# A change to a kernel

A Trainium2 kernel in raw Bass. Each change is traced through the code before it is run; then its result is given, and at the end why.

## The inputs

From the reference program:

~~~python
kernel_name = 'mk_xattn_ffn_d1_seqx_r8_73a04c'
~~~

The reference program's inputs, by name, type and shape:

~~~text
x: float32 [4, 256, 256]
ctx_2048: float32 [4, 64, 256]
L0_ffn_w_gate: float32 [1024, 256]
L0_ffn_w_up: float32 [1024, 256]
L0_ffn_w_down: float32 [256, 1024]
L0_ffn_ln_weight: float32 [1024]
~~~

## The kernel

This version passes the check below. Parts that the changes do not touch are left out, as marked.

~~~python
from contextlib import ExitStack
import concourse.bass as bass
from concourse import mybir
ALU = mybir.AluOpType
ACT = mybir.ActivationFunctionType
# ... lines 6 to 11 stand in the diff
LN_EPS = 1e-5
RMS_EPS = 1e-6
QUANT_EPS = 1e-5
# ... lines 15 to 20 stand in the diff
    SK = ctx_kv.shape[1]
    I = w_gate.shape[0]
    HD = D // HEADS
    SCALE = float(HD) ** -0.5
    T = B * S // P
    PAIRS = B // 2
    NLN = T - PAIRS
    HH = D // P
    HPH = HEADS // HH
    G = P // 32
    C = I // P
    HV = HD + 1
    assert (B, S, SK, D, T, HH, G, C) == (4, 256, 64, 256, 8, 2, 4, 8) and SK * HH == P
# ... lines 34 to 42 stand in the diff
        def sem(name):
# ... lines 44 to 50 stand in the diff
        w_t = [sb(f"w_t{m}", [P, HH, I] if m < DOWN else [P, C, D], BF16) for m in range(3)]
        lnw = sb("lnw", [P, I])
        absum = sb("absum", [P, 6])
        wmean = sb("wmean", [P, 3])
        wscale = sb("wscale", [P, 3])
# ... lines 56 to 61 stand in the diff
        parity = sb("parity", [P, 2])
        masked = sb("masked", [P, SK])
        mval = sb("mval", [P, 1])
# ... lines 65 to 71 stand in the diff
        p_t = sb("p_t", [P, G, PAIRS * HH, P])
        rden = sb("rden", [P, PAIRS, HEADS])
        att = sb("att", [P, PAIRS, D])
        st6 = sb("st6", [P, T + PAIRS, 6])
        mv = sb("mv", [P, T + PAIRS, 2])
        vpe = sb("vpe", [P, T + PAIRS])
# ... lines 78 to 95 stand in the diff
        hmax = sb("hmax", [P, T])
        floor_h = sb("floor_h", [P, T])
        den2 = sb("den2", [P, T, 2])
        rec2 = sb("rec2", [P, T, 2])
# ... lines 100 to 108 stand in the diff
        s_xp = sem("s_xp")
        s_w = [sem(f"s_w{k}") for k in range(6)]
        s_lnw = sem("s_lnw")
        s_out = sem("s_out")
        const0 = sem("const0")
        const_pe = sem("const_pe")
        const_head = sem("const_head")
        const_pow = sem("const_pow")
# ... lines 117 to 131 stand in the diff
        kbd_ready = sem("kbd_ready")
        qt_ready = sem("qt_ready")
        score_ready = sem("score_ready")
        negmax_ready = sem("negmax_ready")
        centred = sem("centred")
# ... lines 137 to 151 stand in the diff
        silu_ready = sem("silu_ready")
# ... lines 153 to 156 left out
        rms_step = sem("rms_step")
# ... lines 158 to 165 stand in the diff
        def filled(eng, name):
# ... lines 167 to 183 stand in the diff
            for par in range(2):
                sp.dma_start(ctxs[SK * par:SK * (par + 1), :, :], ctx_kv.rearrange("b k d -> k b d")).then_inc(s_ctx, 16)
            sp.dma_start(xs[:, 0:B, :], x[:, 0:P, :].rearrange("b p d -> p b d")).then_inc(s_xf, 16)
            def load_weight(m, k):
# ... lines 188 to 194 left out
                sp.dma_start(dst, src).then_inc(s_w[2 * m + k], 16)
            load_weight(GATE, 0)
            load_weight(GATE, 1)
            load_weight(UP, 0)
            load_weight(UP, 1)
# ... lines 200 to 208 stand in the diff
                if t < B:
                    sp.dma_start(out[t, 0:P, :], xs[:, t, :]).then_inc(s_out, 16)
                    n_out += 1
                else:
                    row, pr = (128, t - 4) if t < NLN else (192, t - 6)
                    for q in range(2):
                        sp.dma_start(out[2 * pr + q, row:row + 64, :], xs[64 * q:64 * q + 64, t, :]).then_inc(s_out, 16)
# ... lines 216 to 218 left out
        def _(pool):
            steps = [0]
            def link(ins):
                steps[0] += 1
                ins.then_inc(const0, 1)
                pool.wait_ge(const0, steps[0])
            pool.memset(avg[:, :], 0.5 / SK).then_inc(const_pe, 1)
            link(pool.memset(ident[:, :], 0.0))
            pool.affine_select(out=ident[:, :], in_=ident[:, :], compare_op=ALU.not_equal, fill=1.0, base=0,
                               pattern=[[-1, P]], channel_multiplier=1).then_inc(const_pe, 1)
            link(pool.memset(headsel[:, :], SCALE))
            link(pool.affine_select(out=headsel[:, :], in_=headsel[:, :], compare_op=ALU.is_ge, fill=0.0, base=0,
                                    pattern=[[-HD, HPH]], channel_multiplier=1))
            pool.affine_select(out=headsel[:, :], in_=headsel[:, :], compare_op=ALU.is_ge, fill=0.0, base=HD - 1,
                               pattern=[[HD, HPH]], channel_multiplier=-1).then_inc(const_head, 1)
# ... lines 234 to 239 stand in the diff
                                   ALU.mult, ALU.add).then_inc(vpe_ready, 1)
# ... lines 241 to 306 stand in the diff
            for k in range(T):
                pool.wait_ge(us_ready, k + 1)
                if k >= 3:
                    pool.wait_ge(hr_ready, k - 2)
                pool.tensor_tensor(hw[:, k % 3, :], us[:, k % 3, :], lnw[:, :], ALU.mult).then_inc(hw_ready, 1)
                pool.wait_ge(sq_ready, k + 1)
                pool.tensor_scalar(msq[:, k:k + 1], sumsq[:, k:k + 1], 1.0 / I, RMS_EPS,
                                   ALU.mult, ALU.add).then_inc(rms_step, 1)
                pool.wait_ge(rms_step, k + 1)
                pool.tensor_tensor(den2[:, k, 1:2], msq[:, k:k + 1], half[:, 0:1], ALU.pow).then_inc(rms_ready, 1)
# ... lines 317 to 357 stand in the diff
                               ACT.Exp).then_inc(exp_ready, 1)
            def p_out(i):
# ... lines 360 to 417 stand in the diff
            steps = [0]
            def link(ins):
                steps[0] += 1
                ins.then_inc(chain, 1)
                dve.wait_ge(chain, steps[0])
            stats = [0]
            def row_stats(i, rows):
                dve.bn_stats(st6[:, i, :], rows).then_inc(st_ready, 1)
# ... lines 426 to 437 stand in the diff
                dve.tensor_scalar(qn[:, pr, :], xs[:, 6 + pr, :], mv[:, pr, 0:1], rstd[:, pr:pr + 1],
                                  ALU.subtract, ALU.mult).then_inc(qn_ready, 1)
            def soften(i):
                shape = [P, 2 * B, SK]
                s3 = score_ps[i].rearrange("p (g k) -> p g k", k=SK)
                dve.wait_ge(score_ready, i + 1)
                dve.wait_ge(const_mask, 2)
                link(dve.copy_predicated(s3, masked[:, :].bitcast(U32).rearrange("p (a k) -> p a k", a=1).broadcast_to(shape),
                                         mval[:, :].rearrange("p (a b) -> p a b", a=1).broadcast_to(shape)))
                dve.tensor_reduce(negmax[:, i, :], s3, AX.X, ALU.max, negate=True).then_inc(negmax_ready, 1)
            def weight_scale(m):
                filled(dve, f"mean{m}")
                dve.tensor_scalar(wmean[:, m:m + 1], bank(f"mean{m}")[:, 0:1], QUANT_EPS, None,
# ... lines 451 to 456 stand in the diff
                if m < DOWN:
                    dst = w_t[m][:, :, I // 2 * k:I // 2 * (k + 1)]
# ... lines 459 to 485 stand in the diff
                r = slice(a, a + n)
                dve.wait_ge(wsc_ready, 4)
# ... lines 488 to 497 stand in the diff
                link(dve.reciprocal(rden[:, pr, :], pv[:, :, HD]))
                dve.tensor_tensor(att[:, pr, :].rearrange("p (h v) -> p h v", v=HD), pv[:, :, 0:HD],
                                  rden[:, pr, :].rearrange("p (h a) -> p h a", a=1).broadcast_to([P, HEADS, HD]),
                                  ALU.mult).then_inc(yq_ready, 1)
                dve.wait_ge(yq_ready, 2 * pr + 1)
# ... lines 503 to 537 stand in the diff
                    if k >= 3:
                        dve.wait_ge(sq_ready, k - 2)
                        dve.wait_ge(hw_ready, k - 2)
# ... lines 541 to 559 stand in the diff
                    dve.tensor_reduce(hmax[:, t:t + 1], hw[:, t % 3, :], AX.X, ALU.max,
                                      apply_absolute_value=True).then_inc(hmax_ready, 1)
                    dve.wait_ge(rms_ready, 2 * t + 2)
                    dve.wait_ge(hmax_ready, t + 1)
# ... lines 564 to 583 stand in the diff
                                             ALU.mult, ALU.add).then_inc(o_ready, 1)
        @block.tensor
        def _(pe):
# ... lines 587 to 599 stand in the diff
                    g = HH * b + h
# ... lines 601 to 606 stand in the diff
                for h in range(HH):
# ... lines 608 to 613 stand in the diff
                    for h in range(HH):
# ... lines 615 to 621 left out
                last.then_inc(score_ready, 1)
            def centre(i):
                pe.wait_ge(negmax_ready, i + 1)
# ... lines 625 to 634 stand in the diff
                last.then_inc(ring_full, 1)
            def p_fill(i):
                dst = begin(f"p{i}")
                pe.wait_ge(exp_ready, i + 1)
                for g in range(PAIRS * HH):
                    last = pe.transpose(dst[:, P * g:P * (g + 1)], probs[:, i, g, :], ident[:, :])
                last.then_inc(ring_full, 1)
            def w_fill(m, k):
                dst = begin(f"w{m}{k}")[:, :].bitcast(BF16)
                pe.wait_ge(wt_ready, 2 * m + k + 1 if m < DOWN else 2 * m + 2)
                for j in range(C):
                    if m < DOWN:
                        at = D * (C // 2 * k + j % 4) + P * (j // 4)
                    else:
# ... lines 649 to 659 stand in the diff
                    for h in range(HH):
                        for q in range(2):
                            j = G * h + i
                            last = pe.matmul(acc_ps[pr][64 * q:64 * q + 64, 2 * HV * j:2 * HV * (j + 1)],
                                             p_t[:, i, HH * pr + h, 64 * q:64 * q + 64],
                                             v_bd[:, 2 * pr + q, j, :, :].rearrange("p r v -> p (r v)"),
                                             start=True, stop=True)
# ... lines 667 to 676 stand in the diff
                    for j in range(2):
                        last = pe.matmul(ps[:, 512 * j:512 * (j + 1)], n_xt[:, t, h, :],
                                         w_t[m][:, h, 512 * j:512 * (j + 1)], start=(h == 0), stop=(h == HH - 1))
                last.then_inc(done, 1)
# ... lines 681 to 745 stand in the diff
    import numpy as _np
# ... lines 747 to 762 left out
~~~

## The check

Each version is built for the chip and then run in the instruction-level simulator with its race detector on. The run must end, and the outputs must be finite and agree with the reference within bounds. A version can fail by a data race, a semaphore race, a deadlock, NaN or inf, wrong values, a read of memory that it has not written, or a refusal by the build. The simulator fills memory that was never written with NaN and refuses most reads of bytes that still belong to an earlier tile.

## Change 1, to the kernel above

~~~diff
--- before.py
+++ after.py
@@ -6,6 +6,7 @@
 AX = mybir.AxisListType
 F32 = mybir.dt.float32
 BF16 = mybir.dt.bfloat16
+F16 = mybir.dt.float16
 U32 = mybir.dt.uint32
 P = 128
 HEADS = 16
@@ -15,6 +16,8 @@
 QMAX = 127.0
 MASKED = -10000.0
 MAGIC = 1.5 * 2.0**23
+OFFSET16 = 1536.0
+MAGIC16 = MAGIC + 0x6600
 def xattn_bitnet_ffn(nc: bass.Bass, x: bass.AP, ctx_kv: bass.AP, w_gate: bass.AP, w_up: bass.AP,
                      w_down: bass.AP, ln_w: bass.AP, out: bass.AP):
     B, S, D = x.shape
@@ -34,9 +37,10 @@
     WN = C * D
     INV_N = 1.0 / (I * D)
     GATE, UP, DOWN = range(3)
-    FILLS = ["kT", "qT", "mean0", "p0", "w00", "w01", "mean1", "p1", "p2", "w10", "w11", "p3",
-             "x0", "x1", "x2", "x3", "mean2", "x4", "x5", "w20", "w21", "h0", "h1", "x6", "x7"]
+    FILLS = ["kT", "qT", "mean0", "p0", "mean1", "w00", "w01", "p1", "p2", "xA", "w10", "w11", "p3",
+             "xB", "mean2", "w20", "w21", "h0", "h1", "xC"]
     FILLS += [f"h{t}" for t in range(2, T)]
+    WARM = [8, 0, 0, 0]
     with ExitStack() as stack:
         def sb(name, shape, dt=F32):
             return stack.enter_context(nc.sbuf_tensor(name, shape, dt))
@@ -44,7 +48,7 @@
             return stack.enter_context(nc.semaphore(name))
         xs = sb("xs", [P, T, D])
         ys = sb("ys", [P, T, D])
-        xc = sb("xc", [P, T, D])
+        xn = sb("xn", [P, T, D])
         ctxs = sb("ctxs", [P, B, D])
         wraw = [sb(f"wraw{m}", [P, WN]) for m in range(3)]
         wtern = [sb(f"wtern{m}", [P, WN], BF16) for m in range(3)]
@@ -56,6 +60,9 @@
         junk = sb("junk", [P, 2, I])
         ident = sb("ident", [P, P])
         identb = sb("identb", [P, P], BF16)
+        ident16 = sb("ident16", [P, P], F16)
+        zeros = sb("zeros", [P, 512], BF16)
+        tiny = sb("tiny", [P, 2])
         avg = sb("avg", [P, P])
         fillN = sb("fillN", [P, P])
         headsel = sb("headsel", [P, HPH])
@@ -65,7 +72,6 @@
         k_bd = sb("k_bd", [P, B * HH, 2, SK])
         qn = sb("qn", [P, PAIRS, D])
         q_t = sb("q_t", [P, PAIRS, HH, P])
-        vbar = sb("vbar", [P, B, D])
         v_bd = sb("v_bd", [P, B, HEADS // 2, 2, HV])
         negmax = sb("negmax", [P, G, 2 * B])
         probs = sb("probs", [P, G, PAIRS * HH, 2 * SK])
@@ -78,18 +84,16 @@
         rstd = sb("rstd", [P, T + PAIRS])
         half = sb("half", [P, T])
         mhalf = sb("mhalf", [P, T + PAIRS])
+        negmean = sb("negmean", [P, T])
         amax = sb("amax", [P, T])
         inv_s = sb("inv_s", [P, T])
         s_x = sb("s_x", [P, T])
-        cn = sb("cn", [P, T])
         cgu = sb("cgu", [P, 2, T])
-        n_x = sb("n_x", [P, T, D], BF16)
         n_xt = sb("n_xt", [P, T, HH, P], BF16)
         sg = sb("sg", [P, 2, I])
         us = sb("us", [P, 3, I])
         hw = sb("hw", [P, 3, I])
         hr = sb("hr", [P, 2, I])
-        n_h = sb("n_h", [P, 2, I], BF16)
         n_ht = sb("n_ht", [P, 2, C, P], BF16)
         sumsq = sb("sumsq", [P, T])
         msq = sb("msq", [P, T])
@@ -100,9 +104,10 @@
         cd = sb("cd", [P, T])
         wide = [stack.enter_context(nc.psum_tensor(f"wide{i}", [P, 2 * 512], F32)) for i in range(2)]
         gate_ps, up_ps = wide
-        score_ps = [wide[i // 2][:, 512 * (i % 2):512 * (i % 2) + 512] for i in range(G)]
         ring = [stack.enter_context(nc.psum_tensor(f"ring{i}", [P, 512], F32)) for i in range(2)]
         acc_ps = [stack.enter_context(nc.psum_tensor(f"acc{i}", [P, 512], F32)) for i in range(2)]
+        y_ps = [gate_ps[:, 0:512], gate_ps[:, 512:1024], gate_ps[:, 0:512]]
+        score_ps = [acc_ps[0][:, :], acc_ps[1][:, :], up_ps[:, 0:512], up_ps[:, 512:1024]]
         s_ctx = sem("s_ctx")
         s_xq = sem("s_xq")
         s_xf = sem("s_xf")
@@ -117,15 +122,17 @@
         const_par = sem("const_par")
         const_mask = sem("const_mask")
         vbd_ready = sem("vbd_ready")
-        vbar_ps = sem("vbar_ps")
-        vbar_ready = sem("vbar_ready")
+        yps_ready = sem("yps_ready")
         y_ready = sem("y_ready")
+        zeros_ready = sem("zeros_ready")
+        tiny_ready = sem("tiny_ready")
         yq_ready = sem("yq_ready")
         st_ready = sem("st_ready")
         mv_ready = sem("mv_ready")
         vpe_ready = sem("vpe_ready")
         rstd_ready = sem("rstd_ready")
-        xc_ready = sem("xc_ready")
+        negmean_ready = sem("negmean_ready")
+        xn_ready = sem("xn_ready")
         chain = sem("chain")
         qn_ready = sem("qn_ready")
         ring_full = sem("ring_full")
@@ -137,15 +144,15 @@
         exp_ready = sem("exp_ready")
         pt_ready = sem("pt_ready")
         pv_ready = sem("pv_ready")
+        absd_ready = sem("absd_ready")
         abs_ready = sem("abs_ready")
         wsc_ready = sem("wsc_ready")
-        wr_ready = sem("wr_ready")
+        wra_ready = sem("wra_ready")
+        wrd_ready = sem("wrd_ready")
         wt_ready = sem("wt_ready")
         wT_ready = sem("wT_ready")
-        cn_ready = sem("cn_ready")
         xr_ready = sem("xr_ready")
         cgu_ready = sem("cgu_ready")
-        nx_ready = sem("nx_ready")
         nxt_ready = sem("nxt_ready")
         g_ps = sem("g_ps")
         u_ps = sem("u_ps")
@@ -158,8 +165,8 @@
         rms_ready = sem("rms_ready")
         rec_ready = sem("rec_ready")
         hr_ready = sem("hr_ready")
-        nh_ready = sem("nh_ready")
-        nht_ready = sem("nht_ready")
+        nhta_ready = sem("nhta_ready")
+        nhtd_ready = sem("nhtd_ready")
         down_ps = sem("down_ps")
         cd_ready = sem("cd_ready")
         o_ready = sem("o_ready")
@@ -167,17 +174,22 @@
             eng.wait_ge(ring_full, FILLS.index(name) + 1)
         def bank(name):
             return ring[FILLS.index(name) % 2]
-        READ = {"kT": (kbd_ready, 2), "qT": (qt_ready, 1)}
+        def low16(rows):
+            return rows.bitcast(F16).rearrange("p (i two) -> p i two", two=2)[:, :, 0]
+        READ = {"kT": [(kbd_ready, 2)], "qT": [(qt_ready, 1)]}
         for m in range(3):
-            READ[f"mean{m}"] = (wsc_ready, 2 * m + 1)
+            READ[f"mean{m}"] = [(wsc_ready, 2 * m + 1)]
             for k in range(2):
-                READ[f"w{m}{k}"] = (wT_ready, 2 * m + k + 1)
+                READ[f"w{m}{k}"] = [(wT_ready, 2 * m + k + 1)]
         for i in range(G):
-            READ[f"p{i}"] = (pt_ready, i + 1)
+            READ[f"p{i}"] = [(pt_ready, i + 1)]
+        for g, name in enumerate("ABC"):
+            READ["x" + name] = [(nxt_ready, g + 1)]
         for t in range(T):
-            READ[f"x{t}"] = (nxt_ready, t + 1)
-            READ[f"h{t}"] = (nht_ready, t + 1)
+            READ[f"h{t}"] = [(nhta_ready, t + 1), (nhtd_ready, t + 1)]
         GROUPS = [(0, 4), (4, 2), (6, 2)]
+        def group_of(t):
+            return [i for i, (a, n) in enumerate(GROUPS) if a <= t][-1]
         block = stack.enter_context(nc.Block())
         @block.sync
         def _(sp):
@@ -200,9 +212,9 @@
             for q in range(2):
                 sp.dma_start(xs[64 * q:64 * q + 64, 4:6, :],
                              x[q::2, 128:192, :].rearrange("r q d -> q r d")).then_inc(s_xp, 16)
-            sp.dma_start(lnw[:, :], ln_w.partition_broadcast(P)).then_inc(s_lnw, 16)
             load_weight(DOWN, 0)
             load_weight(DOWN, 1)
+            sp.dma_start(lnw[:, :], ln_w.partition_broadcast(P)).then_inc(s_lnw, 16)
             n_out = 0
             for t in range(T):
                 sp.wait_ge(o_ready, t + 1)
@@ -234,6 +246,26 @@
             pool.memset(mhalf[:, :], -0.5).then_inc(const_pow, 1)
             pool.memset(half[:, :], 0.5).then_inc(const_pow, 1)
             pool.wait_ge(const_pow, 2)
+            pool.memset(mval[:, :], MASKED).then_inc(const_mask, 1)
+            link(pool.memset(masked[:, :], 1.0))
+            link(pool.affine_select(out=masked[0:64, :], in_=masked[0:64, :], compare_op=ALU.is_gt, fill=0.0,
+                                    base=0, pattern=[[1, SK]], channel_multiplier=-1))
+            pool.affine_select(out=masked[64:P, :], in_=masked[64:P, :], compare_op=ALU.is_gt, fill=0.0,
+                               base=0, pattern=[[1, SK]], channel_multiplier=-1).then_inc(const_mask, 1)
+            pool.wait_ge(const_mask, 2)
+            pool.memset(v_bd[:, :, :, :, :], 0.0).then_inc(vbd_ready, 1)
+            pool.memset(fillN[:, :], INV_N).then_inc(const_pe, 1)
+            pool.wait_ge(const_pe, 2)
+            pool.tensor_scalar(identb[:, :], ident[:, :], 1.0, 0.0, ALU.mult, ALU.add).then_inc(const_pe, 1)
+            pool.tensor_scalar(ident16[:, :], ident[:, :], 1.0, 0.0, ALU.mult, ALU.add).then_inc(const_pe, 1)
+            def spread_values(par):
+                rows = slice(SK * par, SK * (par + 1))
+                pool.memset(v_bd[rows, :, :, par, HD:HV], 1.0).then_inc(vbd_ready, 1)
+                for b in range(B):
+                    pool.tensor_scalar(v_bd[rows, b, :, par, 0:HD],
+                                       ctxs[rows, b, :].rearrange("p (h r d) -> p h r d", r=2, d=HD)[:, :, par, :],
+                                       1.0, 0.0, ALU.mult, ALU.add).then_inc(vbd_ready, 1)
+                pool.wait_ge(vbd_ready, 1 + (B + 1) * (par + 1))
             def rows_rstd(n, i0, k):
                 pool.wait_ge(mv_ready, i0 + k if i0 >= PAIRS else k)
                 pool.tensor_scalar(vpe[:, i0:i0 + k], mv[:, i0:i0 + k, 1], 1.0, LN_EPS,
@@ -241,66 +273,34 @@
                 pool.wait_ge(vpe_ready, n + 1)
                 pool.tensor_tensor(rstd[:, i0:i0 + k], vpe[:, i0:i0 + k], mhalf[:, i0:i0 + k],
                                    ALU.pow).then_inc(rstd_ready, 1)
-            pool.memset(mval[:, :], MASKED).then_inc(const_mask, 1)
-            link(pool.memset(masked[:, :], 1.0))
-            link(pool.affine_select(out=masked[0:64, :], in_=masked[0:64, :], compare_op=ALU.is_gt, fill=0.0,
-                                    base=0, pattern=[[1, SK]], channel_multiplier=-1))
-            pool.affine_select(out=masked[64:P, :], in_=masked[64:P, :], compare_op=ALU.is_gt, fill=0.0,
-                               base=0, pattern=[[1, SK]], channel_multiplier=-1).then_inc(const_mask, 1)
-            pool.wait_ge(const_mask, 2)
-            rows_rstd(0, 0, PAIRS)
-            pool.memset(fillN[:, :], INV_N).then_inc(const_pe, 1)
-            pool.wait_ge(const_pe, 2)
-            pool.tensor_copy(identb[:, :], ident[:, :]).then_inc(const_pe, 1)
-            pool.wait_ge(s_ctx, 32)
-            link(pool.memset(v_bd[:, :, :, :, :], 0.0))
-            for par in range(2):
-                rows = slice(SK * par, SK * (par + 1))
-                pool.memset(v_bd[rows, :, :, par, HD:HV], 1.0).then_inc(vbd_ready, 1)
-                for b in range(B):
-                    pool.tensor_copy(v_bd[rows, b, :, par, 0:HD],
-                                     ctxs[rows, b, :].rearrange("p (h r d) -> p h r d", r=2, d=HD)[:, :, par, :]
-                                     ).then_inc(vbd_ready, 1)
-                pool.wait_ge(vbd_ready, (B + 1) * (par + 1))
-            def add_mean(t):
-                pool.tensor_tensor(ys[:, t, :], xs[:, t, :], vbar[:, t, :], ALU.add).then_inc(y_ready, 1)
-            def add_mean_pairs():
-                pool.wait_ge(s_xp, 32)
-                for q in range(2):
-                    r = slice(64 * q, 64 * q + 64)
-                    for pr in range(PAIRS):
-                        pool.tensor_tensor(ys[r, 4 + pr, :], xs[r, 4 + pr, :], vbar[r, 2 * pr + q, :],
-                                           ALU.add).then_inc(y_ready, 1)
-                    pool.wait_ge(y_ready, B + 2 * q + 2)
-            def scale_rows(t):
-                pool.wait_ge(cn_ready, [i for i, (a, n) in enumerate(GROUPS) if a <= t][-1] + 1)
-                pool.tensor_scalar(xc[:, t, :], xc[:, t, :], cn[:, t:t + 1], MAGIC,
-                                   ALU.mult, ALU.add).then_inc(xr_ready, 1)
-            def round_rows(t):
-                pool.wait_ge(xr_ready, t + 1)
-                pool.tensor_scalar(n_x[:, t, :], xc[:, t, :], 1.0, -MAGIC, ALU.mult, ALU.add).then_inc(nx_ready, 1)
+            def normalise(g):
+                a, n = GROUPS[g]
+                pool.tensor_scalar(negmean[:, a:a + n], mv[:, PAIRS + a:PAIRS + a + n, 0], -1.0, 0.0,
+                                   ALU.mult, ALU.add).then_inc(negmean_ready, 1)
+                pool.wait_ge(negmean_ready, g + 1)
+                pool.wait_ge(rstd_ready, g + 2)
+                for t in range(a, a + n):
+                    pool.tensor_scalar(xn[:, t, :], ys[:, t, :], negmean[:, t:t + 1],
+                                       rstd[:, PAIRS + t:PAIRS + t + 1], ALU.add, ALU.mult).then_inc(xn_ready, 1)
             def round_weight(m, k):
                 n = WN // 2
-                pool.wait_ge(wr_ready, 2 * m + k + 1)
-                pool.tensor_scalar(wtern[m][:, n * k:n * (k + 1)], wraw[m][:, n * k:n * (k + 1)], -MAGIC, 1.0,
-                                   ALU.add, ALU.min).then_inc(wt_ready, 1)
-            pool.wait_ge(vbar_ready, HH)
-            pool.wait_ge(s_xf, 16)
-            for t in range(B):
-                add_mean(t)
+                pool.wait_ge((wra_ready, wrd_ready)[k], m + 1)
+                pool.tensor_scalar(wtern[m][:, n * k:n * (k + 1)], wraw[m][:, n * k:n * (k + 1)], 1.0, -MAGIC,
+                                   ALU.mult, ALU.add).then_inc(wt_ready, 1)
+            pool.wait_ge(vbd_ready, 1)
+            pool.wait_ge(s_ctx, 32)
+            spread_values(0)
+            rows_rstd(0, 0, PAIRS)
+            pool.wait_ge(rstd_ready, 1)
+            spread_values(1)
             rows_rstd(1, PAIRS, 4)
             round_weight(GATE, 0)
+            normalise(0)
             round_weight(GATE, 1)
-            for t in range(B):
-                round_rows(t)
             round_weight(UP, 0)
             round_weight(UP, 1)
-            add_mean_pairs()
             rows_rstd(2, PAIRS + 4, 2)
-            for t in range(B, NLN):
-                scale_rows(t)
-            for t in range(B, NLN):
-                round_rows(t)
+            normalise(1)
             round_weight(DOWN, 0)
             round_weight(DOWN, 1)
             pool.wait_ge(s_lnw, 16)
@@ -317,41 +317,39 @@
                 pool.wait_ge(rms_ready, 2 * k + 1)
                 pool.tensor_scalar(floor_h[:, k:k + 1], den2[:, k, 1:2], QUANT_EPS / QMAX, 0.0,
                                    ALU.mult, ALU.add).then_inc(rms_ready, 1)
-                if k == 3:
+                if k == 0:
                     rows_rstd(3, PAIRS + 6, 2)
-                    for t in range(NLN, T):
-                        scale_rows(t)
-                    for t in range(NLN, T):
-                        round_rows(t)
         @block.scalar
         def _(act):
             for q in range(2):
                 act.dma_start(xs[64 * q:64 * q + 64, 6:8, :],
                               x[q::2, 192:256, :].rearrange("r q d -> q r d")).then_inc(s_xq, 16)
-            for h in range(2):
-                act.wait_ge(vbar_ps, h + 1)
-                act.activation(vbar[:, 2 * h:2 * h + 2, :], score_ps[2 + h].rearrange("p (b d) -> p b d", b=2),
-                               ACT.Copy).then_inc(vbar_ready, 1)
+            def load_table(func, n):
+                act.wait_ge(const_pe, 1)
+                act.activation(tiny[:, n:n + 1], avg[:, 0:1], func).then_inc(tiny_ready, 1)
+            load_table(ACT.Exp, 0)
             act.wait_ge(const_par, 1)
             filled(act, "kT")
             for par in range(2):
                 act.activation(k_bd[:, :, par, :], bank("kT")[:, :].rearrange("p (g k) -> p g k", k=SK),
                                ACT.Copy, scale=parity[:, par:par + 1]).then_inc(kbd_ready, 1)
-            filled(act, "qT")
-            act.activation(q_t[:, :, :, :].rearrange("p r h q -> p (r h q)"), bank("qT")[:, :],
-                           ACT.Copy).then_inc(qt_ready, 1)
+            def y_out(j):
+                act.wait_ge(yps_ready, j + 1)
+                act.activation(ys[:, 2 * j:2 * j + 2, :].rearrange("p t d -> p (t d)"), y_ps[j],
+                               ACT.Copy).then_inc(y_ready, 1)
             def abs_sum(m, k):
                 n = WN // 2
+                done = 2 * m + k - 1
                 act.wait_ge(s_w[2 * m + k], 16)
-                if 2 * m + k >= 2:
-                    act.wait_ge(abs_ready, 2 * m + k - 1)
+                if done >= 2:
+                    act.wait_ge(abs_ready, done - 1)
                 act.activation(junk[:, k, 0:n], wraw[m][:, n * k:n * (k + 1)], ACT.Abs,
                                accum_out=absum[:, 2 * m + k:2 * m + k + 1]).then_inc(abs_ready, 1)
-            def scale_weight(m, k):
+            def scale_weight(m):
                 n = WN // 2
                 act.wait_ge(wsc_ready, 2 * m + 2)
-                act.activation(wraw[m][:, n * k:n * (k + 1)], wraw[m][:, n * k:n * (k + 1)], ACT.Copy, bias=MAGIC,
-                               scale=wscale[:, m:m + 1]).then_inc(wr_ready, 1)
+                act.activation(wraw[m][:, 0:n], wraw[m][:, 0:n], ACT.Copy, bias=MAGIC,
+                               scale=wscale[:, m:m + 1]).then_inc(wra_ready, 1)
             def exp(i):
                 act.wait_ge(centred, i + 1)
                 act.activation(probs[:, i, :, :].rearrange("p g k -> p (g k)"), score_ps[i],
@@ -360,58 +358,63 @@
                 filled(act, f"p{i}")
                 act.activation(p_t[:, i, :, :].rearrange("p g q -> p (g q)"), bank(f"p{i}")[:, :],
                                ACT.Copy).then_inc(pt_ready, 1)
-            abs_sum(GATE, 0)
+            y_out(0)
+            filled(act, "qT")
+            act.activation(q_t[:, :, :, :].rearrange("p r h q -> p (r h q)"), bank("qT")[:, :],
+                           ACT.Copy).then_inc(qt_ready, 1)
+            y_out(1)
             abs_sum(GATE, 1)
-            scale_weight(GATE, 0)
-            scale_weight(GATE, 1)
+            scale_weight(GATE)
             exp(0)
             abs_sum(UP, 0)
+            abs_sum(UP, 1)
             exp(1)
             p_out(0)
-            abs_sum(UP, 1)
+            scale_weight(UP)
+            y_out(2)
+            p_out(1)
             exp(2)
-            p_out(1)
-            scale_weight(UP, 0)
-            scale_weight(UP, 1)
             exp(3)
+            load_table(ACT.Silu, 1)
             p_out(2)
-            p_out(3)
             abs_sum(DOWN, 0)
             abs_sum(DOWN, 1)
-            scale_weight(DOWN, 0)
-            scale_weight(DOWN, 1)
             def silu(k):
                 act.wait_ge(g_ps, k + 1)
-                act.wait_ge(cgu_ready, 2 * [i for i, (a, n) in enumerate(GROUPS) if a <= k][-1] + 2)
+                act.wait_ge(cgu_ready, 2 * group_of(k) + 2)
                 if k >= 2:
                     act.wait_ge(us_ready, k - 1)
                 act.activation(sg[:, k % 2, :], gate_ps[:, :], ACT.Silu,
                                scale=cgu[:, 0, k:k + 1]).then_inc(silu_ready, 1)
             silu(0)
-            for k in range(T + 3):
+            p_out(3)
+            for k in range(T + 2):
                 if k + 1 < T:
                     silu(k + 1)
+                if k == 0:
+                    scale_weight(DOWN)
                 if k < T:
                     act.wait_ge(us_ready, k + 1)
-                    act.wait_ge(abs_ready, 6)
+                    act.wait_ge(abs_ready, 5)
                     if k >= 2:
                         act.wait_ge(sq_ready, k - 1)
                     act.activation(junk[:, k % 2, :], us[:, k % 3, :], ACT.Square,
                                    accum_out=sumsq[:, k:k + 1]).then_inc(sq_ready, 1)
-                if k >= 3:
-                    t = k - 3
+                if k >= 2:
+                    t = k - 2
                     filled(act, f"h{t}")
                     if t >= 2:
                         act.wait_ge(down_ps, t - 1)
-                    act.activation(n_ht[:, t % 2, :, :].rearrange("p c q -> p (c q)"),
-                                   bank(f"h{t}")[:, :].bitcast(BF16), ACT.Copy).then_inc(nht_ready, 1)
+                    act.activation(n_ht[:, t % 2, 0:C // 2, :].rearrange("p c q -> p (c q)"),
+                                   bank(f"h{t}")[:, 0:256].bitcast(F16), ACT.Copy,
+                                   bias=-OFFSET16).then_inc(nhta_ready, 1)
                 if 1 <= k <= T:
                     t = k - 1
                     act.wait_ge(rec_ready, t + 1)
                     act.wait_ge(hw_ready, t + 1)
                     if t >= 2:
-                        act.wait_ge(nh_ready, t - 1)
-                    act.activation(hr[:, t % 2, :], hw[:, t % 3, :], ACT.Copy, bias=MAGIC,
+                        filled(act, f"h{t - 2}")
+                    act.activation(hr[:, t % 2, :], hw[:, t % 3, :], ACT.Copy, bias=MAGIC16,
                                    scale=rec2[:, t, 0:1]).then_inc(hr_ready, 1)
         @block.vector
         def _(dve):
@@ -426,12 +429,13 @@
                 stats[0] += 1
                 dve.wait_ge(st_ready, stats[0])
                 dve.bn_aggr(mv[:, i, :], st6[:, i, :]).then_inc(mv_ready, 1)
+            dve.memset(zeros[:, :], 0.0).then_inc(zeros_ready, 1)
+            dve.wait_ge(const_head, 1)
+            dve.tensor_reduce(parity[:, :], headsel[:, :].rearrange("p (i r) -> p r i", r=2), AX.X,
+                              ALU.add).then_inc(const_par, 1)
             dve.wait_ge(s_xq, 32)
             for pr in range(PAIRS):
                 row_stats(pr, xs[:, 6 + pr, :])
-            dve.wait_ge(const_head, 1)
-            dve.tensor_reduce(parity[:, :], headsel[:, :].rearrange("p (i r) -> p r i", r=2), AX.X,
-                              ALU.add).then_inc(const_par, 1)
             dve.wait_ge(rstd_ready, 1)
             dve.wait_ge(mv_ready, PAIRS)
             for pr in range(PAIRS):
@@ -451,6 +455,11 @@
                                   ALU.max).then_inc(wsc_ready, 1)
                 dve.wait_ge(wsc_ready, 2 * m + 1)
                 dve.reciprocal(wscale[:, m:m + 1], wmean[:, m:m + 1]).then_inc(wsc_ready, 1)
+            def scale_weight(m):
+                n = WN // 2
+                dve.wait_ge(wsc_ready, 2 * m + 2)
+                dve.tensor_scalar(wraw[m][:, n:WN], wraw[m][:, n:WN], wscale[:, m:m + 1], MAGIC,
+                                  ALU.mult, ALU.add).then_inc(wrd_ready, 1)
             def weight_t(m, k):
                 filled(dve, f"w{m}{k}")
                 src = bank(f"w{m}{k}")[:, :].bitcast(BF16)
@@ -459,27 +468,16 @@
                     src = src.rearrange("p (h i) -> p h i", h=HH)
                 else:
                     dst = w_t[m][:, C // 2 * k:C // 2 * (k + 1), :].rearrange("p c h -> p (c h)")
-                dve.tensor_scalar(dst, src, -1.0, None, ALU.max).then_inc(wT_ready, 1)
-            def centre_rows(a, n):
-                for t in range(a, a + n):
-                    dve.tensor_scalar(xc[:, t, :], ys[:, t, :], mv[:, PAIRS + t, 0:1], None,
-                                      ALU.subtract).then_inc(xc_ready, 1)
-                dve.wait_ge(xc_ready, a + n)
-                link(dve.tensor_reduce(amax[:, a:a + n], xc[:, a:a + n, :], AX.X, ALU.max, apply_absolute_value=True))
-            def row_scales(g):
+                dve.tensor_scalar(dst, src, 1.0, -1.0, ALU.min, ALU.max).then_inc(wT_ready, 1)
+            def quantise_rows(g):
                 a, n = GROUPS[g]
                 r = slice(a, a + n)
-                rs = rstd[:, PAIRS + a:PAIRS + a + n]
-                dve.wait_ge(rstd_ready, g + 2)
-                link(dve.tensor_tensor(inv_s[:, r], amax[:, r], rs, ALU.mult))
-                link(dve.tensor_scalar(inv_s[:, r], inv_s[:, r], QUANT_EPS, 1.0 / QMAX, ALU.max, ALU.mult))
+                dve.wait_ge(xn_ready, a + n)
+                link(dve.tensor_reduce(amax[:, r], xn[:, r, :], AX.X, ALU.max, apply_absolute_value=True))
+                link(dve.tensor_scalar(inv_s[:, r], amax[:, r], QUANT_EPS, 1.0 / QMAX, ALU.max, ALU.mult))
                 link(dve.reciprocal(s_x[:, r], inv_s[:, r]))
-                dve.tensor_tensor(cn[:, r], s_x[:, r], rs, ALU.mult).then_inc(cn_ready, 1)
-                if g > 0:
-                    return
-                dve.wait_ge(cn_ready, 1)
                 for t in range(a, a + n):
-                    dve.tensor_scalar(xc[:, t, :], xc[:, t, :], cn[:, t:t + 1], MAGIC, ALU.mult,
+                    dve.tensor_scalar(xn[:, t, :], xn[:, t, :], s_x[:, t:t + 1], MAGIC16, ALU.mult,
                                       ALU.add).then_inc(xr_ready, 1)
             def row_factors(g):
                 a, n = GROUPS[g]
@@ -488,10 +486,13 @@
                 for m in (GATE, UP):
                     dve.tensor_scalar(cgu[:, m, r], inv_s[:, r], wmean[:, m:m + 1], None,
                                       ALU.mult).then_inc(cgu_ready, 1)
-            def rows_t(t):
-                filled(dve, f"x{t}")
-                dve.tensor_copy(n_xt[:, t, :, :].rearrange("p h q -> p (h q)"),
-                                bank(f"x{t}")[:, 0:P].bitcast(BF16)).then_inc(nxt_ready, 1)
+            def rows_t(g):
+                a, n = GROUPS[g]
+                name = "x" + "ABC"[g]
+                filled(dve, name)
+                dve.tensor_scalar(n_xt[:, a:a + n, :, :].rearrange("p t h q -> p (t h q)"),
+                                  bank(name)[:, 0:P * n].bitcast(F16), OFFSET16, None,
+                                  ALU.subtract).then_inc(nxt_ready, 1)
             def attend(pr):
                 dve.wait_ge(pv_ready, pr + 1)
                 pv = acc_ps[pr][:, 0:HEADS * HV].rearrange("p (h v) -> p h v", v=HV)
@@ -503,35 +504,33 @@
                 dve.tensor_tensor(ys[:, 6 + pr, :], xs[:, 6 + pr, :], att[:, pr, :], ALU.add).then_inc(yq_ready, 1)
                 dve.wait_ge(yq_ready, 2 * pr + 2)
             def tile_stats(t):
-                if t < NLN:
-                    dve.wait_ge(y_ready, t + 1 if t < B else t + 3)
+                dve.wait_ge(y_ready, t // 2 + 1)
                 row_stats(PAIRS + t, ys[:, t, :])
-            for t in range(4):
-                tile_stats(t)
+            dve.wait_ge(s_w[0], 16)
+            dve.tensor_reduce(absum[:, 0:1], wraw[GATE][:, 0:WN // 2], AX.X, ALU.add,
+                              apply_absolute_value=True).then_inc(absd_ready, 1)
+            tile_stats(0)
+            tile_stats(1)
+            soften(0)
+            tile_stats(2)
+            tile_stats(3)
             weight_scale(GATE)
-            soften(0)
-            dve.wait_ge(mv_ready, PAIRS + 4)
-            centre_rows(0, 4)
-            row_scales(0)
+            scale_weight(GATE)
             soften(1)
+            weight_scale(UP)
+            scale_weight(UP)
+            soften(2)
             weight_t(GATE, 0)
             weight_t(GATE, 1)
-            weight_scale(UP)
+            soften(3)
+            quantise_rows(0)
             row_factors(0)
-            soften(2)
-            soften(3)
+            rows_t(0)
             weight_t(UP, 0)
             weight_t(UP, 1)
-            for t in range(4):
-                rows_t(t)
-            weight_scale(DOWN)
             for t in range(4, NLN):
                 tile_stats(t)
-            dve.wait_ge(mv_ready, PAIRS + 6)
-            centre_rows(4, 2)
-            row_scales(1)
-            row_factors(1)
-            for k in range(T + 4):
+            for k in range(T + 3):
                 if k < T:
                     dve.wait_ge(u_ps, k + 1)
                     dve.wait_ge(silu_ready, k + 1)
@@ -541,19 +540,14 @@
                     dve.scalar_tensor_tensor(us[:, k % 3, :], up_ps[:, :], cgu[:, 1, k:k + 1], sg[:, k % 2, :],
                                              ALU.mult, ALU.mult).then_inc(us_ready, 1)
                 if k == 0:
-                    rows_t(4)
-                    rows_t(5)
-                    weight_t(DOWN, 0)
-                    weight_t(DOWN, 1)
-                if k in (1, 2):
-                    attend(k - 1)
-                    row_stats(PAIRS + 5 + k, ys[:, 5 + k, :])
-                if k == 2:
-                    dve.wait_ge(mv_ready, PAIRS + 8)
-                    centre_rows(6, 2)
-                if k == 4:
-                    rows_t(6)
-                    rows_t(7)
+                    quantise_rows(1)
+                    row_factors(1)
+                    weight_scale(DOWN)
+                    scale_weight(DOWN)
+                    for pr in range(PAIRS):
+                        attend(pr)
+                        row_stats(PAIRS + 6 + pr, ys[:, 6 + pr, :])
+                    rows_t(1)
                 if 1 <= k <= T:
                     t = k - 1
                     dve.wait_ge(hw_ready, t + 1)
@@ -564,20 +558,31 @@
                     link(dve.scalar_tensor_tensor(den2[:, t, 0:1], hmax[:, t:t + 1], 1.0 / QMAX,
                                                   floor_h[:, t:t + 1], ALU.mult, ALU.max))
                     dve.reciprocal(rec2[:, t, :], den2[:, t, :]).then_inc(rec_ready, 1)
+                if k == 1:
+                    weight_t(DOWN, 0)
+                    weight_t(DOWN, 1)
+                    dve.wait_ge(rstd_ready, 4)
+                    for t in range(NLN, T):
+                        dve.tensor_scalar(xn[:, t, :], ys[:, t, :], mv[:, PAIRS + t, 0:1],
+                                          rstd[:, PAIRS + t:PAIRS + t + 1], ALU.subtract,
+                                          ALU.mult).then_inc(xn_ready, 1)
+                    quantise_rows(2)
+                    row_factors(2)
                 if 2 <= k < T + 2:
                     t = k - 2
-                    dve.wait_ge(hr_ready, t + 1)
+                    filled(dve, f"h{t}")
                     if t >= 2:
-                        dve.wait_ge(ring_full, FILLS.index(f"h{t - 2}") + 1)
-                    dve.tensor_scalar(n_h[:, t % 2, :], hr[:, t % 2, :], MAGIC, None, ALU.subtract).then_inc(nh_ready, 1)
+                        dve.wait_ge(down_ps, t - 1)
+                    dve.tensor_scalar(n_ht[:, t % 2, C // 2:C, :].rearrange("p c q -> p (c q)"),
+                                      bank(f"h{t}")[:, 256:512].bitcast(F16), OFFSET16, None,
+                                      ALU.subtract).then_inc(nhtd_ready, 1)
                     dve.wait_ge(rec_ready, t + 1)
                     dve.scalar_tensor_tensor(cd[:, t:t + 1], den2[:, t, 0:1], wmean[:, DOWN:DOWN + 1],
                                              rec2[:, t, 1:2], ALU.mult, ALU.mult).then_inc(cd_ready, 1)
                 if k == 3:
-                    row_scales(2)
-                    row_factors(2)
-                if k >= 4:
-                    t = k - 4
+                    rows_t(2)
+                if k >= 3:
+                    t = k - 3
                     dve.wait_ge(down_ps, t + 1)
                     dve.wait_ge(cd_ready, t + 1)
                     dve.scalar_tensor_tensor(xs[:, t, :], acc_ps[t % 2][:, 0:D], cd[:, t:t + 1], ys[:, t, :],
@@ -587,13 +592,16 @@
             def begin(name):
                 n = FILLS.index(name)
                 if n >= 2:
-                    pe.wait_ge(*READ[FILLS[n - 2]])
+                    for reader, count in READ[FILLS[n - 2]]:
+                        pe.wait_ge(reader, count)
                 return ring[n % 2]
+            def warm(n):
+                for _ in range(n):
+                    pe.matmul(y_ps[1], zeros[:, 0:P], zeros[:, :], start=True, stop=True)
+            pe.wait_ge(zeros_ready, 1)
+            warm(WARM[0])
             pe.wait_ge(const_pe, 2)
             pe.wait_ge(s_ctx, 32)
-            for h in range(2):
-                pe.matmul(score_ps[2 + h], avg[:, :], ctxs[:, 2 * h:2 * h + 2, :].rearrange("p b d -> p (b d)"),
-                          start=True, stop=True).then_inc(vbar_ps, 1)
             dst = begin("kT")
             for b in range(B):
                 for h in range(HH):
@@ -601,6 +609,14 @@
                     last = pe.transpose(dst[:, SK * g:SK * (g + 1)], ctxs[0:SK, b, P * h:P * (h + 1)],
                                         ident[0:SK, 0:SK])
             last.then_inc(ring_full, 1)
+            for j in range(2):
+                pe.matmul(y_ps[j], avg[:, :], ctxs[:, 2 * j:2 * j + 2, :].rearrange("p b d -> p (b d)"),
+                          start=True, stop=False)
+            pe.wait_ge(s_xf, 16)
+            def add_x(j):
+                pe.matmul(y_ps[j], ident[:, :], xs[:, 2 * j:2 * j + 2, :].rearrange("p t d -> p (t d)"),
+                          start=False, stop=True).then_inc(yps_ready, 1)
+            add_x(0)
             dst = begin("qT")
             pe.wait_ge(qn_ready, PAIRS)
             for pr in range(PAIRS):
@@ -608,6 +624,7 @@
                     g = HH * pr + h
                     last = pe.transpose(dst[:, P * g:P * (g + 1)], qn[:, pr, P * h:P * (h + 1)], ident[:, :])
             last.then_inc(ring_full, 1)
+            add_x(1)
             def scores(i):
                 r = slice(32 * i, 32 * i + 32)
                 for pr in range(PAIRS):
@@ -625,10 +642,21 @@
                 pe.matmul(score_ps[i], ident[:, :],
                           negmax[:, i, :].rearrange("p (g a) -> p g a", a=1).broadcast_to([P, 2 * B, SK]),
                           start=False, stop=True, skip_group_check=True).then_inc(centred, 1)
+            def pair_means():
+                pe.wait_ge(s_xp, 32)
+                pe.wait_ge(y_ready, 1)
+                pe.matmul(y_ps[2], ident[:, :], xs[:, 4:6, :].rearrange("p t d -> p (t d)"),
+                          start=True, stop=False, skip_group_check=True)
+                for pr in range(PAIRS):
+                    for q in range(2):
+                        last = pe.matmul(y_ps[2][64 * q:64 * q + 64, D * pr:D * (pr + 1)], avg[:, 0:64],
+                                         ctxs[:, 2 * pr + q, :], start=False, stop=True, skip_group_check=True)
+                last.then_inc(yps_ready, 1)
             def mean(m):
                 dst = begin(f"mean{m}")
-                pe.wait_ge(const_pe, 4)
-                pe.wait_ge(abs_ready, 2 * m + 2)
+                pe.wait_ge(const_pe, 5)
+                pe.wait_ge(absd_ready, 1)
+                pe.wait_ge(abs_ready, 2 * m + 1)
                 for k in range(2):
                     last = pe.matmul(dst[:, 0:1], fillN[:, :], absum[:, 2 * m + k:2 * m + k + 1],
                                      start=(k == 0), stop=(k == 1))
@@ -649,11 +677,15 @@
                         at = I * (j % 2) + P * (C // 2 * k + j // 2)
                     last = pe.transpose(dst[:, P * j:P * (j + 1)], wtern[m][:, at:at + P], identb[:, :])
                 last.then_inc(ring_full, 1)
-            def x_fill(t):
-                dst = begin(f"x{t}")[:, 0:P].bitcast(BF16)
-                pe.wait_ge(nx_ready, t + 1)
-                for h in range(HH):
-                    last = pe.transpose(dst[:, P * h:P * (h + 1)], n_x[:, t, P * h:P * (h + 1)], identb[:, :])
+            def x_fill(g):
+                a, n = GROUPS[g]
+                dst = begin("x" + "ABC"[g])[:, 0:P * n].bitcast(F16)
+                pe.wait_ge(xr_ready, a + n)
+                for t in range(a, a + n):
+                    for h in range(HH):
+                        j = HH * (t - a) + h
+                        last = pe.transpose(dst[:, P * j:P * (j + 1)], low16(xn[:, t, P * h:P * (h + 1)]),
+                                            ident16[:, :])
                 last.then_inc(ring_full, 1)
             def weigh(pr):
                 for i in range(G):
@@ -667,10 +699,13 @@
                 last.then_inc(pv_ready, 1)
             def project(m, t):
                 ps, done = ((gate_ps, g_ps), (up_ps, u_ps))[m]
-                pe.wait_ge(nxt_ready, t + 1)
+                pe.wait_ge(nxt_ready, group_of(t) + 1)
                 if t == 0:
                     pe.wait_ge(wT_ready, 2 * m + 2)
-                    pe.wait_ge(exp_ready, G)
+                    if m == GATE:
+                        pe.wait_ge(y_ready, 3)
+                    else:
+                        pe.wait_ge(exp_ready, G)
                 else:
                     pe.wait_ge(silu_ready if m == GATE else us_ready, t)
                 for h in range(HH):
@@ -681,65 +716,69 @@
             pe.wait_ge(kbd_ready, 2)
             pe.wait_ge(qt_ready, 1)
             scores(0)
+            pe.wait_ge(y_ready, 2)
+            warm(WARM[1])
             scores(1)
             mean(GATE)
-            pe.wait_ge(vbar_ready, 2)
             scores(2)
             centre(0)
             scores(3)
+            warm(WARM[2])
+            p_fill(0)
             centre(1)
-            p_fill(0)
+            mean(UP)
+            warm(WARM[3])
             w_fill(GATE, 0)
             w_fill(GATE, 1)
-            mean(UP)
+            p_fill(1)
             centre(2)
-            p_fill(1)
+            pair_means()
             centre(3)
             p_fill(2)
+            x_fill(0)
             w_fill(UP, 0)
             w_fill(UP, 1)
+            project(GATE, 0)
+            project(UP, 0)
             p_fill(3)
-            for t in range(4):
-                x_fill(t)
+            project(GATE, 1)
+            x_fill(1)
+            mean(DOWN)
             pe.wait_ge(pt_ready, G)
-            pe.wait_ge(vbd_ready, 2 * (B + 1))
+            pe.wait_ge(vbd_ready, 1 + 2 * (B + 1))
             for pr in range(PAIRS):
                 weigh(pr)
-            project(GATE, 0)
-            project(UP, 0)
-            mean(DOWN)
-            project(GATE, 1)
-            for t in range(4, NLN):
-                x_fill(t)
-            w_fill(DOWN, 0)
-            w_fill(DOWN, 1)
-            for k in range(T + 4):
+            for k in range(T + 2):
+                if k == 1:
+                    w_fill(DOWN, 0)
+                    w_fill(DOWN, 1)
+                if 2 <= k:
+                    t = k - 2
+                    dst = begin(f"h{t}")[:, :].bitcast(F16)
+                    pe.wait_ge(hr_ready, t + 1)
+                    for c in range(C):
+                        last = pe.transpose(dst[:, P * c:P * (c + 1)], low16(hr[:, t % 2, P * c:P * (c + 1)]),
+                                            ident16[:, :])
+                    last.then_inc(ring_full, 1)
+                if k == 3:
+                    x_fill(2)
+                if k + 2 < T:
+                    project(GATE, k + 2)
                 if k + 1 < T:
                     project(UP, k + 1)
-                if k + 2 < T:
-                    project(GATE, k + 2)
-                if 3 <= k < T + 3:
-                    t = k - 3
+                if 2 <= k:
+                    t = k - 2
                     if t < 2:
                         pe.wait_ge(wT_ready, 6)
                         pe.wait_ge(yq_ready, 2 * t + 2)
                     else:
                         pe.wait_ge(o_ready, t - 1)
-                    pe.wait_ge(nht_ready, t + 1)
+                    pe.wait_ge(nhta_ready, t + 1)
+                    pe.wait_ge(nhtd_ready, t + 1)
                     for c in range(C):
                         last = pe.matmul(acc_ps[t % 2][:, 0:D], n_ht[:, t % 2, c, :], w_t[DOWN][:, c, :],
                                          start=(c == 0), stop=(c == C - 1))
                     last.then_inc(down_ps, 1)
-                if 2 <= k < T + 2:
-                    t = k - 2
-                    dst = begin(f"h{t}")[:, :].bitcast(BF16)
-                    pe.wait_ge(nh_ready, t + 1)
-                    for c in range(C):
-                        last = pe.transpose(dst[:, P * c:P * (c + 1)], n_h[:, t % 2, P * c:P * (c + 1)], identb[:, :])
-                    last.then_inc(ring_full, 1)
-                if k == 3:
-                    x_fill(6)
-                    x_fill(7)
 _INS = ["x", "ctx_2048", "L0_ffn_w_gate", "L0_ffn_w_up", "L0_ffn_w_down", "L0_ffn_ln_weight"]
 _OUTS = [((4, 256, 256), "float32")]
 def kernel(**inputs):
~~~

### Trace

1. The diff in order.
- Constants: F16, OFFSET16, MAGIC16. FILLS gets a new order with grouped xA/xB/xC, and WARM is added.
- SBUF: xc becomes xn; ident16, zeros, tiny, negmean are added; vbar, cn, n_x, n_h are removed (about 12 KiB per partition freed, under 2 KiB added).
- PSUM: y_ps lies on gate banks 0, 1, 0; score_ps lies on acc0, acc1, up0, up1.
- Semaphores: yps, zeros, tiny, negmean, xn, absd, wra, wrd, nhta, nhtd. READ holds lists.
- SP: lnw loads after DOWN.
- Pool: constants come earlier, then spread_values, normalise, round_weight without the min.
- Act: table loads, y_out, one weight half, half of each n_ht.
- DVE: absum 0, the other weight half, quantise_rows, grouped rows_t, the other half of n_ht.
- PE: warm, means plus x in PSUM, pair_means, transposes of low halves, a loop one trip shorter.

2. Is the low-half trick numerically right? 1.5·2^23 is 0x4B400000. Adding 0x6600+n leaves the low half 0x6600+n. In fp16, 0x6600 is 1536, and the spacing there is 1, so the half reads 1536+n for |n| ≤ 127. Subtracting OFFSET16 gives n, exact in bf16. `low16` takes element 0 of each pair, the low half. ident16 and the PSUM view are both F16. MAGIC16 is an even integer exact in fp32, so ties round as before. Closed.

3. Weights: the lower clamp was in weight_t; now `1.0, -1.0, ALU.min, ALU.max` does both clamps there, on integers that bf16 carries in between. The ternary result is unchanged.

4. Fill order. PE issues kT, qT, mean0, p0, mean1, w00, w01, p1, p2, xA, w10, w11, p3, xB, mean2; then w20, w21 (k=1), h0 (k=2), h1, xC (k=3), h2 and on. FILLS has the same order: w20=15, h0=17, xC=19, h2=20. `begin` waits: w00 on pt_ready 1, w01 on wsc_ready 3, p1 on wT_ready 1, w11 on nxt_ready 1, w20 on nxt_ready 2, h0 on wT_ready 5, xC on both nht semaphores at 1, h3 on nxt_ready 3. Each names the reader of fill n-2.

5. y accumulation. y_ps[1] is written by warm, then by avg with start=True; x is added with start=False. Both stay on PE. y_out(0) waits yps_ready 1, y_out(1) waits 2. avg is 0.5/64 over two copies of 64 rows, which is the mean. pair_means reuses gate bank 0 after y_ready 1. Its full-width start=True product sets the bits, so the 64-partition products add, as the Trainium skill's PSUM page describes. xs[64q.., 4+pr] pairs with ctxs 2pr+q. project(GATE,0) waits y_ready 3 before overwriting; project(UP,0) waits exp_ready 4 for the two score banks.

6. acc banks: do scores 0 and 1 collide with weigh? p_fill(0) and p_fill(1) make PE wait for exp_ready 1 and 2, and weigh comes later. down 0 and 1 wait yq_ready 2 and 4, after attend's reads; later ones wait o_ready t-1. Closed.

7. Absolute sums. Act increments abs_ready for GATE1, UP0, UP1, DOWN0, DOWN1, so the mean thresholds 1, 3, 5 match `2 * m + 1`. GATE0 is DVE's, through absd_ready. junk slot 1 is reused by UP1 after `done - 1` = 1; DOWN0 waits 2, DOWN1 waits 3. Does DVE write wraw[GATE]'s second half without a load wait? Its wsc_ready 2 follows mean0, which follows Act's wait on s_w[1] and its read. Act's first-half write follows absd_ready the same way.

8. Pool counts. vbd_ready is 1 after the zero memset, then 6 and 11; PE waits 11. const_pe reaches 5 with ident16, and mean waits 5 before any x_fill. mv_ready thresholds 2, 6, 8, 10 match 2 query, 4, 2 and 2 row statistics. xn_ready: Pool gives 1 to 6, and DVE waited 6 before it adds 7 and 8, so no wait can be met by mixed increments.

9. Deadlock, early part. Act's y_out(2) needs pair_means, which PE reaches after p_fill(1), needing exp_ready 2 already given and wT_ready 1. exp(2) then needs centre(2), issued before pair_means. silu(0) needs project(GATE,0) and cgu_ready 2; p_fill(3) follows and Act copies p3 after silu(0). No cycle.

10. Loop, trips 0 to 2. DVE k=0 waits xn_ready 6 (Pool normalise(1)), mean2, and weigh, the last two issued by PE before its loop. Act k=0 scales DOWN after wsc_ready 6, then squares; Pool k=0 then gives rms and rows_rstd(3) with mv_ready 10 already met. DVE k=1 needs w20 and w21, which PE fills at k=1 after us_ready 1 and silu_ready 2. At k=2 PE fills h0 from hr(0), issued by Act at k=1 after rec_ready 1.

11. Trips 3, 4 and last. PE k=3 fills h1 and xC (xr_ready 8 from DVE k=1); DVE reads xC at k=3, and project(GATE,6) at k=4 finds nxt_ready 3. hr slot 0 is rewritten for t=2 after h0 is full; n_ht slot 0 after down_ps 1 on both engines. PE ends at k=9 with h7 and down 7; DVE ends at k=10 with output 7. Counts close.

12. Can h evacuation conflict? Act reads `bank(f"h{t}")[:, 0:256]` and DVE reads `[:, 256:512]` after the same ring_full, with no order between them. The bytes are disjoint and both only read, and PE waits for both before refilling. The Trainium skill's PSUM page says reads against reads in one bank and quadrant do collide on silicon. So on the chip this is a real hazard; as a memory race in the simulator it needs a detector that counts read against read.

13. New operands: Act and DVE write no narrow type into PSUM, and Pool touches none. tiny is written in separate columns after avg exists. zeros is written before warm by zeros_ready.

14. Weighing: values, counts, bank reuse and order all close. The riskiest access is the shared h bank read by Act and DVE. For memory contents it is closed by two reads of disjoint columns and by READ's pair `(nhta_ready, t + 1), (nhtd_ready, t + 1)`. Bank-level counting of reads remains the doubt. The forecast is a pass, with a bank conflict as the main alternative.

Verdict before the run: it passes the check (chance of passing: 68 in 100).

### Result

The version failed with a data race.

~~~text
PsumBankConflict: PSUM bank conflict (core 0): DVE READ(ring1) and the earlier Activation READ(ring1) both use PSUM bank 5, partitions 0-31, and nothing orders them: the earlier instruction is Activation instruction #35 and engine DVE is only synchronized with Activation instructions through #32.
Prior Instruction I-321 : ACT Activation wait:S[ring_full]>=18 out=[dt.bfloat16@n_ht_set:[[2048, 128], [1, 512]]] in=[dt.float16@ring1_set:[[1024, 128], [1, 512]], -1536, 1, 0] func=ActivationFunctionType.Copy  update:S[nhta_ready]++1
Current Instruction I-586 : DVE TensorScalarPtr wait:S[ring_full]>=18 out=[dt.bfloat16@n_ht_set+512:[[2048, 128], [1, 512]]] in=[dt.float16@ring1_set+512:[[1024, 128], [1, 512]], 1536] op0=AluOpType.subtract reverse0=False op1=AluOpType.bypass reverse1=False apply_transpose=False is_tensor_scalar_addr=False is_scalar_tensor_tensor=False is_tensor_tensor_scan=False negate_second_output=False  update:S[nhtd_ready]++1
~~~

## Trying a fix

Step 12 found this: bank 5 is `ring1`, holding h0 at `ring_full` 18. Activation #35 (I-321) and the DVE read I-586 are unordered, DVE being synchronized only through #32. The repair tried here orders the two readers: DVE after `nhta_ready`, leaving Act's path to `hr` free.

~~~diff
--- before.py
+++ after.py
@@ -572,4 +572,5 @@
                     t = k - 2
                     filled(dve, f"h{t}")
+                    dve.wait_ge(nhta_ready, t + 1)
                     if t >= 2:
                         dve.wait_ge(down_ps, t - 1)
~~~

The wait puts every DVE read of an h bank after Act's read of it, and PE still waits for both before a refill. Act's copy of tile t needs `us_ready` t+3, which DVE gives earlier in that trip, and never `nhtd_ready` t+1, so no cycle arises. `nhta_ready` rises only on Act, in order. No other printed bank has two concurrent readers; a hidden fault in the late trips remains the main risk. Chance of passing: 87 in 100.

The patched version passed the check.

The pass confirms that ordering the two reads removes the conflict and brings no deadlock; the patched version was not run on a chip. The patch cures the fault and keeps the split, but gives up the overlap of the two copies. The forecast's "needs `us_ready` t+3" holds only through t = 5: Act's trips 8 and 9 skip the square. Letting Act wait on `nhtd_ready` instead would also order them, but ahead of its `hr`.

## Why change 1 failed

The Trainium skill's PSUM page decides it: two engines in one bank and 32-partition quadrant need an order, even for reads of disjoint columns. Before the change Act alone read each h fill, so waiting on that reader before a refill sufficed. On a chip harm comes when the reads overlap: the page measured `PSUM_COLLISION` on 20 of 20 executes for such a pair, mostly with wrong data.

The trace in hindsight. Step 12 reached the exact pair but did not count it as a failure of the check. It said there was "no order between them" and that such reads "do collide on silicon", yet held that the simulator "needs a detector that counts read against read". Step 14 then falsely counted order among what closes, and let "two reads of disjoint columns" close the access. The forecast of a pass assumed that the check judges bytes only, although step 14 itself kept a bank conflict as the main alternative.

The printed code was enough. Both engines call `filled` for the same `h{t}`. For `t` = 0 neither has a further wait between that and its read in the failing version. `READ`'s pair of semaphores is waited on only by PE, so it closes the refill and not this pair; the patched version adds the missing wait on DVE.

The fill indices of step 4 (h0=17, xC=19, h2=20) recount correctly. Step 1 miscounts PE's loop: it goes from `range(T + 4)` to `range(T + 2)`, two trips shorter, while the loops of Act and DVE are one trip shorter. Step 10 calls `mv_ready` 10 already met, but DVE gives it in trip 0 after `scale_weight(DOWN)`, and no wait puts that before Act's square, so Pool may have to wait there. Neither slip bears on the failure.

To carry over. When two different engines access one PSUM bank in the same 32-partition quadrant, reads included, look for an order between the two accesses themselves, by one wait or a chain of waits. Disjoint columns do not replace it, nor does a later wait by PE on both readers.
